# A change to a kernel

A Trainium2 kernel in raw Bass. Each change is traced through the code before it is run; then its result is given, and at the end why.

## The inputs

The reference program's inputs, by name, type and shape:

~~~text
x: float32 [16, 128, 128]
ctx_1024: float32 [16, 128, 128]
mask_BxS2_bf1: bool [16, 128]
L0_xattn_W_Q: float32 [128, 128]
L0_xattn_W_K: float32 [128, 128]
L0_xattn_W_V: float32 [128, 128]
L0_xattn_W_O: float32 [128, 128]
L0_ffn_rhs: float32 [128, 128]
L1_xattn_Wq: float32 [128, 128]
L1_xattn_bq: float32 [128]
L1_xattn_Wk: float32 [128, 128]
L1_xattn_bk: float32 [128]
L1_xattn_Wv: float32 [128, 128]
L1_xattn_bv: float32 [128]
L1_xattn_Wo: float32 [128, 128]
L1_xattn_bo: float32 [128]
L1_ffn_router_w: float32 [128, 8]
L1_ffn_w_gate: float32 [8, 128, 64]
L1_ffn_w_up: float32 [8, 128, 64]
L1_ffn_w_down: float32 [8, 64, 128]
L1_ffn_ws_gate: float32 [128, 128]
L1_ffn_ws_up: float32 [128, 128]
L1_ffn_ws_down: float32 [128, 128]
~~~

## The kernel

This version passes the check below. Parts that the changes do not touch are left out, as marked.

~~~python
from contextlib import ExitStack
import numpy as np
import concourse.bass as bass
from concourse import mybir
F32 = mybir.dt.float32
F32R = mybir.dt.float32r
BF16 = mybir.dt.bfloat16
U8 = mybir.dt.uint8
ALU = mybir.AluOpType
ACT = mybir.ActivationFunctionType
AX = mybir.AxisListType
B, S, D = 16, 128, 128
GB = 4
NG = B // GB
T = GB * S
H0, DH0 = 8, 16
H1, DH1 = 16, 8
NE, FE, FS = 8, 64, 128
NC = NE * FE // 128
NB = NC + 1
TOPK = 6
EPS = 1e-5
MAGIC = 12582912.0
INV127 = float(np.float32(1.0) / np.float32(127.0))
# ... lines 25 to 31 stand in the diff
_at = 0
for _n, _w in PACK:
    COL[_n] = (_at, _at + _w)
    _at += _w
NPACK = _at
KEPT = COL["selW"][0]
SPLITS = [COL["wo0"][0], COL["router"][0], KEPT]
# ... lines 39 to 56 stand in the diff
def bank_of(g, use):
    return (LAST_BANK_OF if is_last(g) else BANK_OF)[use]
def upto(g, use):
    bank = bank_of(g, use)
    return g * len(BANK_USES[bank]) + (LAST_USES if is_last(g) else BANK_USES)[bank].index(use) + 1
# ... lines 62 to 66 left out
def build(nc, x_d, ctx_d, mask_d, pack_d, out_d):
    with ExitStack() as stack:
        def sb(name, shape, dt=F32):
            return stack.enter_context(nc.sbuf_tensor(name, shape, dt))
        def sem(name):
            return stack.enter_context(nc.semaphore(name))
# ... lines 73 to 75 left out
        ident, mask0, mask1, maskM = const("ident"), const("mask0"), const("mask1"), const("maskM")
        down = const("down").rearrange("p (c d) -> p c d", c=NB)
        identr = sb("identr", [128, 128], F32R)
        rowM = sb("rowM", [128, GB * 4], F32R)
# ... lines 80 to 90 left out
        m8 = sb("m8", [B, S], U8)
        mf = sb("mf", [B, S])
# ... lines 93 to 97 left out
        xin, ctx = sb("xin", [128, GB, D]), sb("ctx", [128, GB, D])
        mk8 = sb("mk8", [128, GB, S], U8)
        mrow, omk, mdiag, fill = (sb(n, [128, GB, S]) for n in ("mrow", "omk", "mdiag", "fill"))
# ... lines 101 to 103 left out
        lnx = [sb(f"lnx{i}", [128, GB, D]) for i in (0, 1, 3)]
        lnx.insert(2, lnx[0])
        lnT0, ctxT, cfT = (sb(n, [128, T]) for n in ("lnT0", "ctxT", "cfT"))
        lnT2 = lnT0
        Qm0 = sb("Qm0", [128, 4, T])
        Kg0 = sb("Kg0", [128, T])
        Vm0 = sb("Vm0", [128, GB, H0, 32])
        negM0 = sb("negM0", [128, S], F32R)
        E0 = [sb(f"E0_{i}", [128, H0, S]) for i in range(2)]
        hs = sb("hs", [128, 6, S])
        hsum = [sb(f"hsum{i}", [128, S]) for i in range(2)]
        hrec = [sb(f"hrec{i}", [128, S]) for i in range(2)]
        O0T = sb("O0T", [128, T])
        x1, x2, xb, x3, y3 = (sb(n, [128, GB, D]) for n in ("x1", "x2", "xb", "x3", "y3"))
        amax, lscale, lrec = (sb(n, [128, GB]) for n in ("amax", "lscale", "lrec"))
        qz = sb("qz", [128, GB, D])
# ... lines 120 to 134 stand in the diff
        Oq = sb("Oq", [128, GB, D])
        O1T = sb("O1T", [128, T])
        T3h, T3l = sb("T3h", [128, T], F32R), sb("T3l", [128, T], F32R)
        lgs = sb("lgs", [128, T])
        tk = {n: sb(f"tk_{n}", [128, GB]) for n in ("nmax", "sum", "rec")}
        tke, tkp, rank, Wt = (sb(n, [128, GB, NE]) for n in ("tke", "tkp", "rank", "Wt"))
        ge, gt, gmix = (sb(n, [128, GB, NE, NE]) for n in ("ge", "gt", "gmix"))
        Wx = sb("Wx", [128, T], F32R)
        sg = [sb(f"sg{i}", [128, T]) for i in range(2)]
        hid = [sb(f"hid{i}", [128, T]) for i in range(2)]
        psA = stack.enter_context(nc.psum_tensor("psA", [128, 1024], F32))
        bank = {"A0": psA[:, 0:512], "A1": psA[:, 512:1024]}
        psC = stack.enter_context(nc.psum_tensor("psC", [128, 1024], F32))
        bank["C0"], bank["C1"] = psC[:, 0:512], psC[:, 512:1024]
        psE = stack.enter_context(nc.psum_tensor("psE", [128, 1024], F32))
        bank["C2"], bank["C3"] = psE[:, 0:512], psE[:, 512:1024]
        for n in ("D", "O"):
            bank[n] = stack.enter_context(nc.psum_tensor("ps" + n, [128, 512], F32))[:, :]
        def scores0(g, b):
# ... lines 154 to 159 stand in the diff
        drained = {b: sem(f"drained_{b}") for b in BANK_USES}
        s_pack = [sem(f"s_pack{i}") for i in range(4)]
        s_mask, s_x, s_ctx, s_mk, s_out = sem("s_mask"), sem("s_x"), sem("s_ctx"), sem("s_mk"), sem("s_out")
        zeroed = sem("zeroed")
        cst = {n: sem("c_" + n) for n in ("ones", "act", "mf", "psT", "mcol", "psN", "mtmp", "masks", "rq",
                                          "psR", "cb", "wlo", "whi", "vs")}
        mk = {n: sem("mk_" + n) for n in ("row", "diag", "four", "fill")}
# ... lines 167 to 173 left out
        k_written, q_written, ks1_dma = sem("k_written"), sem("q_written"), sem("ks1_dma")
# ... lines 175 to 193 left out
        def _(sp):
            def load_x(g):
                if not first_group(g):
                    sp.wait_ge(drained["A0"], upto(g - 1, "O0p"))
                sp.dma_start(xin[:], x_d[bass.ts(g, GB)].rearrange("b t d -> t b d")).then_inc(s_x, 16)
            def load_ctx(g):
                if not first_group(g):
                    sp.wait_ge(mk["row"], g)
                    sp.wait_ge(full["A0"], upto(g - 1, "cfT"))
                sp.dma_start(ctx[:], ctx_d[bass.ts(g, GB)].rearrange("b t d -> t b d")).then_inc(s_ctx, 16)
                sp.dma_start(mk8[:], mask_d[bass.ts(g, GB)].partition_broadcast(128)).then_inc(s_mk, 16)
            def keys_out(g):
                sp.wait_ge(kh1_ready, g + 1)
                sp.dma_start(k_part[0], Kh1[:].bitcast(F32)).then_inc(k_written, 16)
                sp.dma_start(k_part[2], Kh1[:].bitcast(F32)).then_inc(k_written, 16)
                sp.wait_ge(drained["A1"], upto(g, "K1"))
# ... lines 210 to 216 stand in the diff
                    sp.dma_start(q_part[part], Qh1[:].bitcast(F32)).then_inc(q_written, 16)
                sp.wait_ge(drained["A0"], upto(g, "Q1"))
                sp.dma_start(q_part[2], Ql1[:].bitcast(F32)).then_inc(q_written, 16)
            def queries_in(g, b):
# ... lines 221 to 231 stand in the diff
                sp.dma_start(out_d[bass.ts(m, GB)].rearrange("b t d -> t b d"), y3[:]).then_inc(s_out, 16)
            load_x(0)
            sp.dma_start(m8[:], mask_d).then_inc(s_mask, 16)
            at = 0
            for i, end in enumerate(SPLITS):
                sp.dma_start(pack[:, at:end], pack_d[:, at:end]).then_inc(s_pack[i], 16)
                at = end
                if i == 0:
                    load_ctx(0)
            sp.dma_start(raw[:, 0:NPACK - KEPT], pack_d[:, KEPT:]).then_inc(s_pack[3], 16)
            def stage_a(g):
                keys_out(g)
                if has_next(g):
# ... lines 245 to 251 stand in the diff
                queries_in(g, 1)
            def both(g):
                queries_in(g - 1, 2)
                queries_in(g - 1, 3)
# ... lines 256 to 261 left out
            skewed(sp, stage_a, both, stage_c)
            sp.wait_ge(s_out, 16 * NG + 1)
        @block.gpsimd
        def _(pool):
            p = nc.gpsimd
            p.memset(nhalf[:], -0.5).then_inc(zeroed, 1)
            def zero(*tensors):
                for t in tensors:
                    a = t[:]
                    p.memset(a.bitcast(F32) if a.dtype == F32R else a, 0.0).then_inc(zeroed, 1)
# ... lines 272 to 274 left out
            def masks(g):
                pool.wait_ge(mk["row"], g + 1)
                wait(pool, mk["fill"], g * GB)
                p.tensor_tensor(omk[:], ones[:].unsqueeze(1).to_broadcast([128, GB, 128]), mrow[:], ALU.subtract)
                p.tensor_tensor(mdiag[:], mrow[:], ident.unsqueeze(1).to_broadcast([128, GB, 128]),
                                ALU.mult).then_inc(mk["diag"], 1)
# ... lines 281 to 291 left out
            def bias_residual(g):
                pool.wait_ge(x2_ready, g + 1)
                pool.wait_ge(cst["cb"], 1)
                if not first_group(g):
                    pool.wait_ge(drained["C3"], upto(g - 1, "O1p1"))
                p.tensor_tensor(xb[:], x2[:], cb1[:].unsqueeze(1).to_broadcast([128, GB, D]), ALU.add).then_inc(xb_ready, 1)
            def stage_a(g):
                p.memset(ones[:], 1.0).then_inc(cst["ones"], 1)
                pool.wait_ge(zeroed, 1)
                p.memset(y3[:], 0.0).then_inc(s_out, 1)
                rstd(0, g)
                pool.wait_ge(s_pack[0], 16)
# ... lines 304 to 310 stand in the diff
                headsum(g, 3)
                zero(QS1)
                rstd(1, g)
                pool.wait_ge(s_pack[1], 16)
# ... lines 315 to 331 left out
        def _(act):
            a = nc.scalar
            def wfull(use, g):
                act.wait_ge(full[bank_of(g, use)], upto(g, use))
            def normalize(i, src, g):
                act.wait_ge(ln[i]["shift"], g + 1)
                if i == 0:
                    wait(act, full["A1"], prev(g, "lnT2"))
                elif i == 1:
                    wait(act, q_int, g)
                elif i == 2:
                    act.wait_ge(full["A0"], upto(g, "lnT0"))
                for b in range(GB // 2):
                    ins = a.activation(lnx[i][:, b], src[:, b], ACT.Identity, bias=lnnm[i][:, b:b + 1],
                                       scale=lnrs[i][:, b:b + 1])
                ins.then_inc(ln[i]["out"], 1)
            def prev(g, use):
                return 0 if first_group(g) else upto(g - 1, use)
# ... lines 350 to 367 left out
            def a1_v(g):
# ... lines 369 to 371 left out
                a.copy(dst, bank["O"].rearrange("p (n j d) -> p n j d", j=2, d=DH0)).then_inc(v0_drained, 1)
            def a2_exp(g, b):
# ... lines 374 to 377 left out
                a.activation(E0[b % 2][:].rearrange("p h q -> p (h q)"), scores0(g, b)[:, :], ACT.Exp, scale=0.25).then_inc(exp0, 1)
            def a3_o0(g):
                act.wait_ge(av0, GB * g + GB)
                wait(act, full["A0"], prev(g, "O0p"))
                a.copy(O0T[:], bank["O"]).then_inc(o0_drained, 1)
            def a3_ctx(g):
                wfull("cfT", g)
                wait(act, full["A1"], prev(g, "K1"))
                a.copy(cfT[:], bank["A0"]).then_inc(drained["A0"], 1)
            def a3_k1(g):
                wfull("K1", g)
# ... lines 389 to 394 left out
            def a3_v1(g):
                wfull("V1", g)
# ... lines 397 to 399 left out
                for b in range(GB):
                    dst = bass.AP(tensor=VS1[:].tensor, offset=b * H1 * 64,
                                  ap=[[GB * H1 * 64, 128], [4 * 64, 4], [72, 4], [1, DH1]])
                    src = bank["A0"][:, 128 * b:128 * b + 128].rearrange("p (w j d) -> p w j d", w=4, j=4)
                    ins = a.activation(dst, src, ACT.Copy, scale=mkeep4[:, b:b + 1])
                ins.then_inc(drained["A0"], 1)
            def a3_t2(g):
                wfull("lnT2", g)
                a.copy(lnT2[:], bank["A1"]).then_inc(drained["A1"], 1)
            def a3_q1(g):
                wfull("Q1", g)
                wait(act, q_written, 48 * g)
# ... lines 412 to 425 stand in the diff
                wfull(use, m)
                a.copy(OU[:, 2 * half:2 * half + 2].rearrange("p b w q -> p (b w q)"),
                       bank[BANK_OF[use]]).then_inc(drained[BANK_OF[use]], 1)
            def c2_oT(m, half):
                wfull(f"OT{half}", m)
                cols = slice(256 * half, 256 * half + 256)
                a.copy(O1T[:, cols], bank["C2"][:, cols]).then_inc(drained["C2"], 1)
            def c2_ln(m):
                normalize(3, x3, m)
            def c2_t(m):
                wfull("T3", m)
                a.copy(T3h[:], bank["C0"]).then_inc(t3h_ready, 1)
            def c2_router(m):
                wfull("lg", m)
                a.copy(lgs[0:NE, :], bank["C1"][0:NE, :]).then_inc(drained["C1"], 1)
            def c2_exp(m):
                act.wait_ge(drained["C2"], upto(m, "lgT"))
                a.activation(tke[:], tke[:], ACT.Exp).then_inc(tks["exp"], 1)
            def c2_w(m):
                wfull("WtT", m)
                a.copy(Wx[0:NE, :], bank["D"][0:NE, :]).then_inc(wxh_ready, 1)
            def c2_silu(m, i):
                wfull(f"G{i}", m)
                if i >= 2:
                    last = "U0" if i == 2 else f"W{i - 3}"
                    act.wait_ge(drained[bank_of(m, last)], upto(m, last))
                bG = bank_of(m, f"G{i}")
                a.activation(sg[i % 2][:], bank[bG], ACT.Silu).then_inc(drained[bG], 1)
            act.wait_ge(s_pack[0], 16)
            a.copy(identr[:], ident).then_inc(cst["act"], 1)
            def late_constants():
# ... lines 457 to 461 left out
                a.copy(rowM[:], const("rowM"))
                a.copy(selW[:].rearrange("p c k -> p (c k)"), raw_sel).then_inc(cst["whi"], 1)
            def stage_a(g):
                a1_ln(g)
                a1_t(g)
                act.wait_ge(zeroed, 2)
# ... lines 468 to 478 left out
                a3_km(g)
                a3_v1(g)
                normalize(2, x2, g)
                a3_t2(g)
# ... lines 483 to 506 stand in the diff
                a3_o0(g)
                c2_oT(m, 1)
                a3_k1(g)
                a3_v1(g)
# ... lines 511 to 522 left out
                c2_silu(m, 3)
                c2_silu(m, 4)
                a3_q1(g)
                warm_exp()
                if has_next(g):
# ... lines 528 to 536 stand in the diff
                c2_oT(m, 1)
                c2_ln(m)
                c2_t(m)
                c2_router(m)
                c2_exp(m)
# ... lines 542 to 548 left out
        def _(dve):
            v = nc.vector
            def wfull(use, g):
                dve.wait_ge(full[bank_of(g, use)], upto(g, use))
            def stats(i, src, g):
                for b in range(GB):
                    ins = v.bn_stats(lnst[i][:, b], src[:, b])
# ... lines 556 to 565 left out
            def shift(i, g):
                dve.wait_ge(ln[i]["rstd"], g + 1)
                v.scalar_tensor_tensor(out=lnnm[i][:], in0=lnmv[i][:, :, 0], scalar=-1.0, in1=lnrs[i][:],
                                       op0=ALU.mult, op1=ALU.mult).then_inc(ln[i]["shift"], 1)
            def normalize(i, src, g):
                shift(i, g)
                if i == 0 and not first_group(g):
                    dve.wait_ge(full["A1"], upto(g - 1, "lnT2"))
                elif i == 2:
                    dve.wait_ge(full["A0"], upto(g, "lnT0"))
                for b in range(GB // 2, GB):
                    ins = v.tensor_scalar(lnx[i][:, b], src[:, b], lnmv[i][:, b, 0:1], lnrs[i][:, b:b + 1], ALU.subtract,
                                          ALU.mult)
                ins.then_inc(ln[i]["out2"], 1)
            def a1_mask(g):
                dve.wait_ge(s_mk, 16 * g + 16)
                wait(dve, mk["diag"], g)
                v.tensor_copy(mrow[:], mk8[:]).then_inc(mk["row"], 1)
# ... lines 584 to 589 left out
            def a2_norm(g, b):
# ... lines 591 to 597 left out
                v.tensor_tensor(e[:], e[:], hrec[b % 2][:].unsqueeze(1).to_broadcast([128, H0, S]), ALU.mult).then_inc(attn0, 1)
            def a3_fill(g):
                if not first_group(g):
                    dve.wait_ge(drained["A0"], upto(g - 1, "V1"))
                    dve.wait_ge(full["A0"], upto(g - 1, "cfT"))
# ... lines 603 to 606 left out
                for b in range(GB):
                    v.scalar_tensor_tensor(out=fill[:, b], in0=omk[:, b], scalar=mfill4[:, b:b + 1], in1=mdiag[:, b],
                                           op0=ALU.mult, op1=ALU.add).then_inc(mk["fill"], 1)
            def a3_sums(g):
                if not first_group(g):
                    dve.wait_ge(full["D"], upto(g - 1, "AV23"))
                dst = bass.AP(tensor=VS1[:].tensor, offset=32, ap=[[GB * H1 * 64, 128], [H1 * 64, GB], [256, 4], [65, 4]])
                src = mkeep4[:].unsqueeze(2).unsqueeze(3).to_broadcast([128, GB, 4, 4])
                v.tensor_copy(dst, src).then_inc(ones1_ready, 1)
# ... lines 616 to 620 left out
            def a3_x1(g):
                wfull("O0p", g)
                v.tensor_tensor(x1[:], bank3("A0"), xin[:], ALU.add).then_inc(drained["A0"], 1)
            def a3_stats1(g):
                dve.wait_ge(drained["A0"], upto(g, "O0p"))
                stats(1, x1, g)
            def a3_quant(g):
                dve.wait_ge(ln[1]["out"], g + 1)
                dve.wait_ge(ln[1]["out2"], g + 1)
                v.tensor_reduce(amax[:], lnx[1][:], AX.X, ALU.max, apply_absolute_value=True).then_inc(q_amax, 1)
                dve.wait_ge(q_amax, g + 1)
                v.tensor_scalar(lscale[:], amax[:], 1e-12, INV127, ALU.max, ALU.mult).then_inc(q_scale, 1)
# ... lines 633 to 635 left out
                for b in range(GB):
                    ins = v.tensor_scalar(qz[:, b], lnx[1][:, b], lrec[:, b:b + 1], MAGIC, ALU.mult, ALU.add)
                ins.then_inc(q_int, 1)
            def a3_qT(g):
                wfull("qT", g)
                v.tensor_scalar(qT[:], bank["A1"], -MAGIC, None, ALU.add).then_inc(drained["A1"], 1)
            def a3_x2(g):
                wfull("qmm", g)
                for b in range(GB):
                    ins = v.scalar_tensor_tensor(out=qres[:, b], in0=bank3("A0")[:, b], scalar=lscale[:, b:b + 1],
                                                 in1=rscale[:], op0=ALU.mult, op1=ALU.mult)
                ins.then_inc(drained["A0"], 1)
                dve.wait_ge(drained["A0"], upto(g, "qmm"))
# ... lines 649 to 653 left out
            def a3_q1(g):
                dve.wait_ge(qh1_ready, g + 1)
                wait(dve, q_written, 48 * g)
                v.scalar_tensor_tensor(out=Ql1[:], in0=bank["A0"], scalar=const("bq1"), in1=Qh1[:].bitcast(F32),
                                       op0=ALU.add, op1=ALU.subtract).then_inc(drained["A0"], 1)
            def b_max(m, p):
                use = f"max{p}"
                wfull(use, m)
                v.tensor_reduce(negM1[:, 8 * p:8 * p + 8], pair_of(m, p)[:, :].rearrange("p (j k) -> p j k", j=8), AX.X,
                                ALU.max, negate=True).then_inc(drained[bank_of(m, use)], 1)
# ... lines 664 to 676 stand in the diff
                ps = bank[BANK_OF[use]].rearrange("p (n c) -> p n c", n=8)
                v.reciprocal(Rq[:, half], ps[:, :, 32:36]).then_inc(rec1, 1)
                dve.wait_ge(rec1, 2 * m + half + 1)
                out = Oq[:, 2 * half:2 * half + 2].rearrange("p b (n j d) -> p (b n) j d", j=4, d=DH1)
                v.tensor_tensor(out, ps[:, :, 0:32].rearrange("p n (j d) -> p n j d", j=4),
                                Rq[:, half].unsqueeze(3).to_broadcast([128, 8, 4, DH1]),
                                ALU.mult).then_inc(drained[BANK_OF[use]], 1)
            def c2_x3(m, half):
                use = f"O1p{half}"
                wfull(use, m)
                dve.wait_ge(xb_ready, m + 1)
                pair = slice(2 * half, 2 * half + 2)
                v.tensor_tensor(x3[:, pair], bank3("C3")[:, pair], xb[:, pair], ALU.add).then_inc(drained["C3"], 1)
                dve.wait_ge(drained["C3"], upto(m, use))
                for b in (2 * half, 2 * half + 1):
                    ins = v.bn_stats(lnst[3][:, b], x3[:, b])
                ins.then_inc(ln[3]["stats"], 1)
                if half:
                    dve.wait_ge(ln[3]["stats"], 2 * m + 2)
                    aggregate(3, m)
            def c2_t(m):
                dve.wait_ge(t3h_ready, m + 1)
                v.tensor_tensor(T3l[:], bank["C0"], T3h[:].bitcast(F32), ALU.subtract).then_inc(drained["C0"], 1)
            def c2_soft(m):
                wfull("lgT", m)
                lg = bank3("C2")[:, :, 0:NE]
                v.tensor_reduce(tk["nmax"][:], lg, AX.X, ALU.max, negate=True).then_inc(tks["max"], 1)
                dve.wait_ge(tks["max"], m + 1)
                v.tensor_tensor(tke[:], lg, tk["nmax"][:].unsqueeze(2).to_broadcast([128, GB, NE]), ALU.add)\
                    .then_inc(drained["C2"], 1)
            def c2_topk(m):
                dve.wait_ge(tks["exp"], m + 1)
                v.tensor_reduce(tk["sum"][:], tke[:], AX.X, ALU.add).then_inc(tks["sum"], 1)
# ... lines 710 to 712 left out
                v.tensor_tensor(tkp[:], tke[:], tk["rec"][:].unsqueeze(2).to_broadcast([128, GB, NE]), ALU.mult)\
                    .then_inc(tks["p"], 1)
                dve.wait_ge(tks["p"], m + 1)
                pj = tkp[:].unsqueeze(2).to_broadcast([128, GB, NE, NE])
# ... lines 717 to 719 left out
            def c2_keep(m):
                dve.wait_ge(tks["ge"], m + 1)
                tri = const("tri").rearrange("p (i j) -> p i j", i=NE).unsqueeze(1).to_broadcast([128, GB, NE, NE])
                v.tensor_tensor(gmix[:], ge[:], tri, ALU.mult).then_inc(tks["mix"], 1)
# ... lines 724 to 726 left out
                v.tensor_reduce(rank[:], gt[:], AX.X, ALU.add).then_inc(tks["rank"], 1)
                dve.wait_ge(tks["rank"], m + 1)
                v.scalar_tensor_tensor(out=Wt[:], in0=rank[:], scalar=TOPK - 0.5, in1=tkp[:], op0=ALU.is_lt,
                                       op1=ALU.mult).then_inc(tks["w"], 1)
            def c2_w(m):
                dve.wait_ge(wxh_ready, m + 1)
                v.tensor_tensor(Wx[32:32 + NE, :], bank["D"][0:NE, :], Wx[0:NE, :].bitcast(F32),
                                ALU.subtract).then_inc(drained["D"], 1)
            def c2_hidden(m, i):
                bG, bU = bank_of(m, f"G{i}"), bank_of(m, f"U{i}")
                dve.wait_ge(drained[bG], upto(m, f"G{i}"))
                wfull(f"U{i}", m)
                if i == 0:
                    v.tensor_tensor(hid[0][:], sg[0][:], bank[bU], ALU.mult).then_inc(drained[bU], 1)
                else:
                    v.tensor_tensor(sg[i % 2][:], sg[i % 2][:], bank[bU], ALU.mult).then_inc(drained[bU], 1)
            def c2_weigh(m, i):
                n, bU = NB * m + i, bank_of(m, f"U{i}")
                wfull(f"W{i - 1}", m)
                dve.wait_ge(drained[bU], upto(m, f"U{i}"))
                if i >= 2:
                    dve.wait_ge(down_done, n - 1)
                v.tensor_tensor(hid[i % 2][:], sg[i % 2][:], bank["D"], ALU.mult).then_inc(drained["D"], 1)
            def c2_out(m):
                dve.wait_ge(down_done, NB * m + NB)
                dve.wait_ge(s_out, 16 * m + 1)
                v.tensor_tensor(y3[:], bank3("O"), x3[:], ALU.add).then_inc(y_drained, 1)
            def setup():
# ... lines 755 to 757 left out
                v.tensor_copy(mcol[:], bank["C0"][:, 0:B]).then_inc(cst["mcol"], 1)
                dve.wait_ge(cst["psN"], 1)
                dve.wait_ge(cst["mcol"], 1)
                v.tensor_scalar(mtmp[:, 0], bank["C1"][:, 0:B], 1.0, None, ALU.max).then_inc(cst["mtmp"], 1)
                v.tensor_scalar(mtmp[:, 2], bank["C1"][:, 0:B], 0.5, None, ALU.is_lt).then_inc(cst["mtmp"], 1)
# ... lines 763 to 766 left out
                v.tensor_tensor(mfill[:], mcol[:], mtmp[:, 1], ALU.mult).then_inc(cst["masks"], 1)
                dve.wait_ge(cst["masks"], 2)
            def setup2():
                dve.wait_ge(s_pack[1], 16)
                v.tensor_reduce(rtmp[:, 0:1], const("rhsT"), AX.X, ALU.max, apply_absolute_value=True).then_inc(cst["rq"], 1)
                dve.wait_ge(cst["rq"], 1)
                v.tensor_scalar(rtmp[:, 1:2], rtmp[:, 0:1], 1e-12, INV127, ALU.max, ALU.mult).then_inc(cst["rq"], 1)
# ... lines 774 to 776 left out
                v.tensor_scalar(rq[:, 0], const("rhsT"), rtmp[:, 2:3], MAGIC, ALU.mult, ALU.add).then_inc(cst["rq"], 1)
                v.tensor_copy(rq[:, 1], rtmp[:, 1:2].to_broadcast([128, 128])).then_inc(cst["rq"], 1)
                dve.wait_ge(s_out, 1)
                v.tensor_copy(y3[:, 0], const("bv1").to_broadcast([128, 128])).then_inc(cst["rq"], 1)
            def setup2_end():
                dve.wait_ge(cst["psR"], 1)
                v.tensor_scalar(rhsq[:], bank["C2"][:, 0:128], -MAGIC, None, ALU.add)
                v.tensor_copy(rscale[:], bank["C2"][:, 128:256])
                v.tensor_tensor(cb1[:], bank["C2"][:, 256:384], const("bo1"), ALU.add).then_inc(cst["cb"], 1)
# ... lines 786 to 795 left out
            def stage_a(g):
# ... lines 797 to 819 left out
                a3_quant(g)
                a3_qT(g)
                a3_x2(g)
                a3_stats2(g)
# ... lines 824 to 830 stand in the diff
                def maxima(begin, end):
                    for p in range(begin, end):
                        b_max(m, p)
                a1_mask(g)
# ... lines 835 to 903 left out
        def _(pe):
            t = nc.tensor
            def claim(use, g):
                bk = bank_of(g, use)
                if bk in ("A0", "A1") or (LAST_USES if is_last(g) else BANK_USES)[bk].index(use) > 0:
                    wait(pe, drained[bk], upto(g, use) - 1)
                return bank[bk]
            def done(ins, use, g=None):
                ins.then_inc(full[bank_of(g, use)], 1)
            def wdrained(use, g):
                pe.wait_ge(drained[bank_of(g, use)], upto(g, use))
# ... lines 915 to 928 left out
            def a1_p(g):
                wdrained("lnT0", g)
                project("Q0", const("wq0"), lnT0[:], g)
                wdrained("ctxT", g)
# ... lines 933 to 939 left out
            def a2_scores(g, b):
                n = GB * g + b
                if b == 0:
                    pe.wait_ge(drained["A0"], upto(g, "Q0"))
                    pe.wait_ge(drained["A1"], upto(g, "K0"))
# ... lines 945 to 950 left out
                cols = slice(128 * b, 128 * b + 128)
                for k in range(2):
                    half = slice(64 * k, 64 * k + 64)
# ... lines 954 to 963 left out
            def a2_av(g, b):
# ... lines 965 to 968 left out
                cols = slice(128 * b, 128 * b + 128)
# ... lines 970 to 981 left out
            def a3_k1(g):
                wdrained("cfT", g)
                project("K1", const("wk1"), cfT[:], g)
            def a3_v1(g):
# ... lines 986 to 989 left out
                done(ins, "V1")
            def a3_o0(g):
                pe.wait_ge(o0_drained, g + 1)
                ps = claim("O0p", g)
# ... lines 994 to 996 left out
                done(ins, "O0p")
# ... lines 998 to 1000 left out
            def a3_qmm(g):
                wdrained("qT", g)
                ps = claim("qmm", g)
                for b in range(GB):
                    ins = t.matmul(ps[:, 128 * b:128 * b + 128], qT[:, 128 * b:128 * b + 128], rhsq[:], start=True, stop=True)
                done(ins, "qmm")
# ... lines 1007 to 1010 left out
            def a3_q1(g):
                wdrained("lnT2", g)
                project("Q1", const("wq1"), lnT2[:], g)
            def b_scores(m, p):
                b, half = divmod(p, 2)
                cols = slice(128 * b, 128 * b + 128)
                if p == 0:
                    pe.wait_ge(qh1_ready, m + 1)
                    pe.wait_ge(km1_ready, 4 * m + 4)
                claim(f"max{p}", m)
                for k in range(2):
                    r = slice(64 * half + 32 * k, 64 * half + 32 * k + 32)
                    ins = t.matmul(pair_of(m, p)[:, 512 * k:512 * k + 512], Qh1[r, cols], Km1[r, :, cols], start=True, stop=True)
                done(ins, f"max{p}", m)
            def b_turn(m, b=None):
                for p in (6, 7) if b is None else (2 * b + 1,):
# ... lines 1027 to 1050 stand in the diff
                    wdrained("V1", m)
                if b % 2 == 0:
                    claim(use, m)
                for w in range(2):
                    cols = slice(256 * (b % 2) + 128 * w, 256 * (b % 2) + 128 * w + 128)
                    for j in range(4):
# ... lines 1057 to 1063 stand in the diff
                    ins.then_inc(av_even, 1)
            def c2_back(m, half):
                wdrained(("AV01", "AV23")[half], m)
                use = f"TO{half}"
                ps = claim(use, m)
                for n in range(4):
                    ins = t.transpose(ps[:, 128 * n:128 * n + 128], OU[:, 2 * half + n // 2, n % 2], ident)
                done(ins, use)
            def c2_oT(m, half):
                wdrained(f"TO{half}", m)
                ps = claim(f"OT{half}", m)
                for b in (2 * half, 2 * half + 1):
                    ins = t.transpose(ps[:, 128 * b:128 * b + 128], Oq[:, b], ident)
                done(ins, f"OT{half}")
            def c2_o(m, half):
                wdrained(f"OT{half}", m)
                ps = claim(f"O1p{half}", m)
                for b in (2 * half, 2 * half + 1):
                    ins = t.matmul(ps[:, 128 * b:128 * b + 128], O1T[:, 128 * b:128 * b + 128], const("wo1"),
                                   start=True, stop=True)
                done(ins, f"O1p{half}")
            def c2_t(m):
                pe.wait_ge(ln[3]["out"], m + 1)
                pe.wait_ge(ln[3]["out2"], m + 1)
                turn("T3", lnx[3], m)
# ... lines 1089 to 1092 left out
            def c2_router(m):
                wdrained("T3", m)
                ps = claim("lg", m)
                done(split_product(ps[0:NE, :], routerH[:], routerL[:]), "lg")
            def c2_lgT(m):
                wdrained("lg", m)
                ps = claim("lgT", m)
                for b in range(GB):
                    ins = t.transpose(ps[:, 128 * b:128 * b + 128], lgs[:, 128 * b:128 * b + 128], ident)
                done(ins, "lgT")
            def c2_wT(m):
                pe.wait_ge(tks["w"], m + 1)
                ps = claim("WtT", m)
                for b in range(GB):
                    ins = t.transpose(ps[0:NE, 128 * b:128 * b + 128], Wt[:, b], ident)
                done(ins, "WtT")
# ... lines 1109 to 1114 left out
            def c2_w(m, i):
                if i == 1:
                    wdrained("WtT", m)
                ps = claim(f"W{i - 1}", m)
                done(t.matmul(ps, selW[:, i - 1], Wx[:], start=True, stop=True), f"W{i - 1}")
            def c2_down(m, i):
                c = (i - 1) % NB
                if i == 0:
                    wdrained("U0", m)
                    pe.wait_ge(o0_drained, min(m + 2, NG) if isinstance(m, int) else m + 2)
                else:
                    wdrained(f"W{i - 1}", m)
# ... lines 1127 to 1130 left out
            def setup():
                pe.wait_ge(s_pack[0], 16)
                pe.wait_ge(cst["mf"], 1)
                t.transpose(bank["C0"][:, 0:B], mf[:], ident[0:B, 0:B]).then_inc(cst["psT"], 1)
                pe.wait_ge(cst["mcol"], 1)
                pe.wait_ge(cst["ones"], 1)
                t.matmul(bank["C1"][:, 0:B], ones[:], mcol[:], start=True, stop=True).then_inc(cst["psN"], 1)
            def setup2():
                pe.wait_ge(cst["rq"], 6)
                t.transpose(bank["C2"][:, 0:128], rq[:, 0], ident)
                t.transpose(bank["C2"][:, 128:256], rq[:, 1], ident)
                t.matmul(bank["C2"][:, 256:384], y3[:, 0], const("wo1"), start=True, stop=True).then_inc(cst["psR"], 1)
# ... lines 1143 to 1174 left out
                c2_down(m, i)
            def both(g):
                m = g - 1
                def maxima(begin, end):
# ... lines 1179 to 1186 stand in the diff
                a2_scores(g, 0)
                maxima(4, 7)
                a2_bias(g, 0)
                maxima(7, 8)
# ... lines 1191 to 1214 stand in the diff
                c2_o(m, 0)
                a2_av(g, GB - 1)
                c2_back(m, 1)
                c2_oT(m, 1)
                a3_o0(g)
# ... lines 1220 to 1245 left out
                if has_next(g):
                    a1(g + 1)
            def stage_c(m):
                b_scores(m, 0)
# ... lines 1250 to 1265 stand in the diff
                c2_back(m, 1)
                c2_oT(m, 1)
                c2_o(m, 1)
                c2_t(m)
                c2_router(m)
# ... lines 1271 to 1286 left out
def kernel(x, ctx_1024, mask_BxS2_bf1, L0_xattn_W_Q, L0_xattn_W_K, L0_xattn_W_V, L0_xattn_W_O, L0_ffn_rhs,
# ... lines 1288 to 1291 left out
    def arr(a):
        return np.asarray(a)
    def experts_in(w, ws):
        return np.concatenate([arr(w).transpose(1, 0, 2).reshape(D, NE * FE), arr(ws)], axis=1)
    def experts_out(w, ws):
        return np.concatenate([arr(w).reshape(NC, 128, D), arr(ws)[None]], axis=0).transpose(1, 0, 2).reshape(128, NB * D)
    p = np.arange(128)
    j4 = np.arange(4)
    e8 = np.arange(NE)
    f = np.float32
    parts = {
        "ident": np.eye(128, dtype=f),
        "wq0": arr(L0_xattn_W_Q).T, "wk0": arr(L0_xattn_W_K).T,
        "wv01": np.concatenate([arr(L0_xattn_W_V).T, arr(L1_xattn_Wv).T], axis=1),
        "mask0": (p[:, None] // DH0 % 4 == j4).astype(f), "mask1": (p[:, None] // DH1 % 4 == j4).astype(f),
        "bq1": arr(L1_xattn_bq)[:, None], "bk1": arr(L1_xattn_bk)[:, None], "bv1": arr(L1_xattn_bv)[:, None],
# ... lines 1308 to 1319 stand in the diff
    arrays = {
        "x": np.ascontiguousarray(arr(x)),
        "ctx": np.ascontiguousarray(arr(ctx_1024)),
        "mask": np.ascontiguousarray(arr(mask_BxS2_bf1)).view(np.uint8),
        "pack": np.ascontiguousarray(np.concatenate([parts[n] for n, _ in PACK], axis=1)),
    }
    nc = bacc.Bacc("TRN2", target_bir_lowering=False, num_devices=1)
    ins = [nc.dram_tensor("in_" + n, arrays[n].shape, mybir.dt.from_np(arrays[n].dtype), kind="ExternalInput").ap() for n in _INS]
    out = nc.dram_tensor("out", (B, S, D), F32, kind="ExternalOutput").ap()
# ... lines 1329 to 1331 left out
~~~

## The check

Each version is built for the chip and then run in the instruction-level simulator with its race detector on. The run must end, and the outputs must be finite and agree with the reference within bounds. A version can fail by a data race, a semaphore race, a deadlock, NaN or inf, wrong values, a read of memory that it has not written, or a refusal by the build. The simulator fills memory that was never written with NaN and refuses most reads of bytes that still belong to an earlier tile.

## Change 1, to the kernel above

~~~diff
--- before.py
+++ after.py
@@ -25,7 +25,7 @@
 SCALE1 = float(np.float32(1.0) / np.sqrt(np.float32(DH1)))
 PACK = [("ident", 128), ("wq0", 128), ("wk0", 128), ("wv01", 256), ("mask0", 4), ("mask1", 4),
         ("bq1", 1), ("bk1", 1), ("bv1", 1), ("wo0", 128), ("rhsT", 128), ("wq1", 128), ("wk1", 128), ("wo1", 128),
-        ("bo1", 128), ("maskM", 4), ("tri", 64), ("rowM", GB * 4),
+        ("bo1", 128), ("maskM", 2), ("tri", 64), ("rowM", GB * 4),
         ("router", 8), ("down", NB * 128),
         ("selW", NC * 128), ("gate", NB * 128), ("up", NB * 128)]
 COL = {}
@@ -39,18 +39,20 @@
 BANK_USES = {
     "A0": ["lnT0", "Q0", "cfT", "O0p", "V1", "qmm", "Q1"],
     "A1": ["ctxT", "K0", "K1", "qT", "lnT2"],
-    "C0": [f"max{p}" for p in range(0, 8, 2)] + [f"s{u}" for u in range(0, 16, 3)] + ["T3", "G0", "G2", "G4"],
-    "C1": [f"s{u}" for u in range(1, 16, 3)] + ["TO1", "lg", "G1", "G3"],
-    "C2": [f"max{p}" for p in range(1, 8, 2)] + [f"s{u}" for u in range(2, 16, 3)] + ["OT0", "OT1", "lgT", "U0", "U2", "U4"],
-    "C3": ["AV01", "TO0", "O1p0", "O1p1", "U1", "U3"],
-    "D": ["MT", "AV23", "WtT", "W0", "W1", "W2", "W3"],
+    "C0": [f"max{p}" for p in range(0, 8, 2)] + [f"s{v}" for v in range(0, 8, 2)] + ["T3", "G0", "G2", "G4"],
+    "C1": ["TO0", "TO1", "lg", "G1", "G3"],
+    "C2": [f"max{p}" for p in range(1, 8, 2)] + [f"s{v}" for v in range(1, 8, 2)] + ["OT0", "OT1", "lgT", "U0", "U2", "U4"],
+    "C3": ["O1p0", "O1p1", "U1", "U3"],
+    "D": ["MT", "AV01", "AV23", "WtT", "W0", "W1", "W2", "W3"],
+    "O": [],
 }
 LAST_USES = {bank: [use for use in uses if use[:3] != "max"] for bank, uses in BANK_USES.items()}
 LAST_USES["A0"] += [f"max{p}" for p in range(8)]
 for _use, _from, _to in (("G2", "C0", "A0"), ("U2", "C2", "A1")):
     LAST_USES[_from].remove(_use)
     LAST_USES[_to].append(_use)
-LAST_USES["D"][:1] = [f"MT{b}" for b in range(GB)]
+LAST_USES["D"].remove("MT")
+LAST_USES["O"] += [f"MT{b}" for b in range(GB)]
 BANK_OF, LAST_BANK_OF = ({use: bank for bank, uses in table.items() for use in uses} for table in (BANK_USES, LAST_USES))
 def is_last(g):
     return isinstance(g, int) and g == NG - 1
@@ -120,15 +122,15 @@
         qT = sb("qT", [128, T], BF16)
         qres = qz
         Kh1, Kl1, Qh1, Ql1 = (sb(n, [128, T], F32R) for n in ("Kh1", "Kl1", "Qh1", "Ql1"))
-        KS1 = sb("KS1", [96, 4, T], F32R)
-        QS1 = sb("QS1", [96, 2, 4, 4, S], F32R)
+        KS1 = sb("KS1", [128, 4, T], F32R)
+        QS1 = sb("QS1", [128, 2, 4, 2, S], F32R)
         Km1 = sb("Km1", [128, 4, T], F32R)
         VS1 = sb("VS1", [128, GB, H1, 64])
-        negM1 = sb("negM1", [128, 128])
+        negM1 = sb("negM1", [128, 64])
         pause, warm = sb("pause", [128, 1]), sb("warm", [128, 1])
-        MX = sb("MX", [128, 4, S], F32R)
-        E1 = [sb(f"E1_{i}", [128, 4, 4, S]) for i in range(2)]
-        raw = E1[1][:].rearrange("p g j q -> p (g j q)")
+        MX = sb("MX", [128, 2, S], F32R)
+        E1 = [sb(f"E1_{i}", [128, 2, 2, 2, 2, S]) for i in range(2)]
+        raw = E1[1][:].rearrange("p w h k j q -> p (w h k j q)")
         raw_sel, raw_gu = raw[:, 0:NC * 128], raw[:, NC * 128:(NC + 2 * NB) * 128]
         OU = sb("OU", [128, GB, 2, S])
         Rq = sb("Rq", [128, 2, 8, 4])
@@ -154,6 +156,8 @@
             return psC if first_group(g) and b % 2 else psA
         def pair_of(m, p):
             return psA if is_last(m) else (psC, psE)[p % 2]
+        def scores1(v):
+            return (psC, psE)[v % 2]
         k_stack, q_stack = (nc.dram_tensor(n, (3 * D, T), F32).ap() for n in ("k_stack", "q_stack"))
         k_part, q_part = (a.rearrange("(p s) t -> s p t", s=3) for a in (k_stack, q_stack))
         full = {b: sem(f"full_{b}") for b in BANK_USES}
@@ -210,7 +214,9 @@
                 sp.dma_start(k_part[1], Kl1[:].bitcast(F32)).then_inc(k_written, 16)
             def keys_in(g):
                 sp.wait_ge(k_written, 48 * g + 48)
-                sp.dma_start(KS1[:].bitcast(F32), k_stack.rearrange("(w r) t -> r w t", w=4)).then_inc(ks1_dma, 16)
+                src = k_stack.rearrange("(w h r) t -> h r w t", w=4, h=2)
+                for h in range(2):
+                    sp.dma_start(KS1[64 * h:64 * h + 48].bitcast(F32), src[h]).then_inc(ks1_dma, 16)
             def queries_out(g):
                 sp.wait_ge(qh1_ready, g + 1)
                 for part in range(2):
@@ -221,11 +227,12 @@
                 if b == 0:
                     sp.wait_ge(q_written, 48 * g + 48)
                 if b >= 2:
-                    use = f"s{4 * b - 5}"
+                    use = f"s{2 * b - 3}"
                     sp.wait_ge(full[BANK_OF[use]], upto(g, use))
                 src = q_stack.rearrange("(w j r) t -> j r w t", w=4, j=4)
                 for j in range(4):
-                    sp.dma_start(QS1[24 * j:24 * j + 24, b % 2, :, j].bitcast(F32),
+                    row = 64 * (j // 2) + 24 * (j % 2)
+                    sp.dma_start(QS1[row:row + 24, b % 2, :, j % 2].bitcast(F32),
                                  src[j][:, :, 128 * b:128 * b + 128]).then_inc(qs1_dma[b % 2], 16)
             def store(m):
                 sp.wait_ge(y_drained, m + 1)
@@ -245,7 +252,7 @@
                     load_ctx(g + 1)
                     load_x(g + 1)
                 if first_group(g):
-                    sp.wait_ge(zeroed, 7)
+                    sp.wait_ge(zeroed, 5)
                 queries_out(g)
                 keys_in(g)
                 queries_in(g, 0)
@@ -304,7 +311,7 @@
                 zero(Vm0)
                 masks(g)
                 pool.wait_ge(cst["ones"], 1)
-                zero(negM1, MX, lgs, Wx)
+                zero(lgs, Wx)
                 headsum(g, 0)
                 headsum(g, 1)
                 headsum(g, 2)
@@ -412,14 +419,14 @@
                 a.activation(Qh1[:], bank["A0"], ACT.Identity, bias=const("bq1")).then_inc(qh1_ready, 1)
             def warm_exp():
                 a.activation(warm[:], ident[:, 0:1], ACT.Exp)
-            def c1_exp(m, u):
-                use = f"s{u}"
+            def c1_exp(m, v):
+                use = f"s{v}"
                 wfull(use, m)
-                if u == 8:
+                if v == 4:
                     act.wait_ge(av_even, 2 * m + 1)
-                elif u == 12:
-                    act.wait_ge(full["C3"], upto(m, "AV01"))
-                a.activation(E1[u // 4 % 2][:, u % 4].rearrange("p j q -> p (j q)"), bank[BANK_OF[use]], ACT.Exp,
+                elif v == 6:
+                    act.wait_ge(full["D"], upto(m, "AV01"))
+                a.activation(E1[v // 2 % 2][:, v % 2].rearrange("p h k j q -> p (h k j q)"), scores1(v)[:, :], ACT.Exp,
                              scale=SCALE1).then_inc(drained[BANK_OF[use]], 1)
             def c1_out(m, half):
                 use = ("AV01", "AV23")[half]
@@ -483,24 +490,24 @@
                 a3_q1(g)
                 a1_ln(g + 1)
                 a1_t(g + 1)
-                act.wait_ge(zeroed, 7)
+                act.wait_ge(zeroed, 5)
             def both(g):
                 m = g - 1
                 def exps(begin, end):
-                    for u in range(begin, end):
-                        c1_exp(m, u)
+                    for v in range(begin, end):
+                        c1_exp(m, v)
                 a1_q(g)
                 a1_k(g)
                 a2_exp(g, 0)
                 a2_exp(g, 1)
                 a1_v(g)
-                exps(0, 4)
+                exps(0, 2)
                 a2_exp(g, 2)
-                exps(4, 10)
+                exps(2, 5)
                 a2_exp(g, 3)
-                exps(10, 13)
+                exps(5, 6)
                 c1_out(m, 0)
-                exps(13, 16)
+                exps(6, 8)
                 c2_oT(m, 0)
                 a3_ctx(g)
                 c1_out(m, 1)
@@ -528,9 +535,9 @@
                     a1_ln(g + 1)
                     a1_t(g + 1)
             def stage_c(m):
-                for u in range(16):
-                    c1_exp(m, u)
-                    if u == 11:
+                for v in range(8):
+                    c1_exp(m, v)
+                    if v == 5:
                         c1_out(m, 0)
                 c2_oT(m, 0)
                 c1_out(m, 1)
@@ -664,13 +671,15 @@
             def b_mx(m, b=None):
                 if b is None:
                     wfull("MT", m)
+                    src = bank["D"]
                 else:
                     wfull(f"MT{b}", m)
                     if b > 0:
-                        wfull(f"s{4 * b - 1}", m)
-                src = bank["D"][0:64, 0:128].unsqueeze(1).to_broadcast([64, 4, 128])
-                v.tensor_tensor(MX[0:64], src, maskM[0:64].unsqueeze(2).to_broadcast([64, 4, 128]),
-                                ALU.mult).then_inc(drained["D"], 1)
+                        wfull(f"s{2 * b - 1}", m)
+                    src = bank["O"]
+                v.tensor_tensor(MX[:], src[:, 0:128].unsqueeze(1).to_broadcast([128, 2, 128]),
+                                maskM.unsqueeze(2).to_broadcast([128, 2, 128]),
+                                ALU.mult).then_inc(drained["D" if b is None else "O"], 1)
             def c2_rec(m, half):
                 use = f"TO{half}"
                 wfull(use, m)
@@ -824,7 +833,7 @@
                 a1_stats(g + 1)
                 normalize(2, x2, g)
                 normalize(0, xin, g + 1)
-                dve.wait_ge(zeroed, 7)
+                dve.wait_ge(zeroed, 5)
                 a3_q1(g)
             def both(g):
                 m = g - 1
@@ -1027,24 +1036,34 @@
                     wdrained(f"max{p}", m)
                 use = "MT" if b is None else f"MT{b}"
                 ps = claim(use, m)
-                done(t.transpose(ps[:, 0:128], negM1[:], ident), use, m)
-            def c1_scores(m, u):
-                b, G = divmod(u, 4)
+                done(t.transpose(ps[:, 0:128], negM1[:].unsqueeze(1).to_broadcast([128, 2, 64]), ident), use, m)
+            def c1_scores(m, v):
+                b, w = divmod(v, 2)
                 cols = slice(128 * b, 128 * b + 128)
-                if u == 0:
-                    pe.wait_ge(ks1_dma, 16 * m + 16)
+                if v == 0:
+                    pe.wait_ge(ks1_dma, 32 * m + 32)
                     if not is_last(m):
                         wdrained("MT", m)
-                if G == 0:
+                if w == 0:
                     if is_last(m):
                         wdrained(f"MT{b}", m)
                     pe.wait_ge(qs1_dma[b % 2], 128 * m + 64 * (b // 2) + 64)
-                ps = claim(f"s{u}", m)
-                t.matmul(ps, KS1[:, G, cols], QS1[:, b % 2, G].rearrange("r j q -> r (j q)"), start=True, stop=False)
-                done(t.matmul(ps, rowM[:, u:u + 1].to_broadcast([128, 128]), MX[:].rearrange("p j q -> p (j q)"), start=False, stop=True), f"s{u}")
+                claim(f"s{v}", m)
+                ps = scores1(v)
+                for k in range(2):
+                    G = 2 * w + k
+                    u = 4 * b + G
+                    for h in range(2):
+                        t.matmul(ps[:, 512 * h + 256 * k:512 * h + 256 * k + 256], KS1[64 * h:64 * h + 48, G, cols],
+                                 QS1[64 * h:64 * h + 48, b % 2, G].rearrange("r j q -> r (j q)"), start=True, stop=False)
+                    for h in range(2):
+                        r = slice(64 * h, 64 * h + 64)
+                        ins = t.matmul(ps[:, 512 * h + 256 * k:512 * h + 256 * k + 256], rowM[r, u:u + 1].to_broadcast([64, 128]),
+                                       MX[r].rearrange("p j q -> p (j q)"), start=False, stop=True)
+                done(ins, f"s{v}")
             def c1_av(m, b):
-                for u in range(4 * b + 1, 4 * b + 4):
-                    wdrained(f"s{u}", m)
+                for v in (2 * b, 2 * b + 1):
+                    wdrained(f"s{v}", m)
                 use = ("AV01", "AV23")[b // 2]
                 if b == 0:
                     pe.wait_ge(ones1_ready, m + 1)
@@ -1057,7 +1076,8 @@
                         for k in range(2):
                             G = 2 * w + k
                             ins = t.matmul(bank[BANK_OF[use]][64 * k:64 * k + 64, cols], VS1[:, b, 4 * G + j, :],
-                                           E1[b % 2][:, G, j, :], start=(j == 0), stop=(j == 3), tile_position=(0, 64 * k))
+                                           E1[b % 2][:, w, j // 2, k, j % 2, :], start=(j == 0), stop=(j == 3),
+                                           tile_position=(0, 64 * k))
                 if b % 2:
                     done(ins, use)
                 else:
@@ -1179,8 +1199,8 @@
                     for p in range(begin, end):
                         b_scores(m, p)
                 def scores(begin, end):
-                    for u in range(begin, end):
-                        c1_scores(m, u)
+                    for v in range(begin, end):
+                        c1_scores(m, v)
                 a1_p(g)
                 maxima(0, 4)
                 a1_v(g)
@@ -1191,24 +1211,23 @@
                 a2_scores(g, 1)
                 b_turn(m)
                 a2_bias(g, 1)
-                scores(0, 3)
+                scores(0, 2)
                 a2_scores(g, 2)
-                scores(3, 5)
+                scores(2, 3)
                 a2_av(g, 0)
-                scores(5, 6)
                 a2_bias(g, 2)
                 c1_av(m, 0)
-                scores(6, 8)
+                scores(3, 4)
                 a2_scores(g, 3)
                 a2_av(g, 1)
-                scores(8, 10)
+                scores(4, 5)
                 a2_bias(g, 3)
-                scores(10, 12)
+                scores(5, 6)
                 c1_av(m, 1)
                 a2_av(g, 2)
-                scores(12, 16)
+                scores(6, 8)
+                c1_av(m, 2)
                 c2_back(m, 0)
-                c1_av(m, 2)
                 c2_oT(m, 0)
                 a3_ctx(g)
                 c1_av(m, GB - 1)
@@ -1250,16 +1269,16 @@
                 b_scores(m, 1)
                 b_turn(m, 0)
                 for b in range(GB):
-                    for u in range(4 * b, 4 * b + 4):
-                        if b + 1 < GB and u % 2 == 0:
-                            b_scores(m, u // 2 + 2)
-                        c1_scores(m, u)
+                    for v in range(2 * b, 2 * b + 2):
+                        if b + 1 < GB:
+                            b_scores(m, v + 2)
+                        c1_scores(m, v)
                     if b + 1 < GB:
                         b_turn(m, b + 1)
                     if b in (1, 2):
                         c1_av(m, b - 1)
+                c1_av(m, 2)
                 c2_back(m, 0)
-                c1_av(m, 2)
                 c2_oT(m, 0)
                 c1_av(m, GB - 1)
                 c2_o(m, 0)
@@ -1308,12 +1327,12 @@
         "wo0": arr(L0_xattn_W_O).T, "rhsT": arr(L0_ffn_rhs).T,
         "wq1": arr(L1_xattn_Wq).T, "wk1": arr(L1_xattn_Wk).T, "wo1": arr(L1_xattn_Wo).T,
         "bo1": np.broadcast_to(arr(L1_xattn_bo), (128, D)),
-        "maskM": (p[:, None] % 4 == j4).astype(f),
+        "maskM": (p[:, None] % 4 == 2 * (p[:, None] // 64) + np.arange(2)).astype(f),
         "tri": np.broadcast_to((e8[None, :] < e8[:, None]).astype(f).reshape(1, NE * NE), (128, NE * NE)),
         "router": arr(L1_ffn_router_w),
         "gate": experts_in(L1_ffn_w_gate, L1_ffn_ws_gate), "up": experts_in(L1_ffn_w_up, L1_ffn_ws_up),
         "down": experts_out(L1_ffn_w_down, L1_ffn_ws_down),
-        "rowM": (p[:, None] // 4 == np.arange(4 * GB)).astype(f),
+        "rowM": (p[:, None] % 64 // 4 == np.arange(4 * GB)).astype(f),
         "selW": ((p[:, None, None] % 32 == 2 * np.arange(NC)[None, :, None] + (p // FE)[None, None, :])
                  & (p[:, None, None] < 64)).astype(f).reshape(128, -1),
     }
~~~

### Trace

1. Hunks in order.
- `PACK`: `maskM` narrows from 4 to 2 columns.
- `BANK_USES`: score uses become `s0..s7`, even in C0 and odd in C2. TO0 moves to C1 as its first entry, AV01 moves to D, and C3 keeps O1p0, O1p1, U1, U3. O gets an entry, with MT0..MT3 for the last group.
- SBUF: KS1 and QS1 go to 128 rows, negM1 to 64 columns, MX to [128, 2, S]. E1 is reshaped to [128, 2, 2, 2, 2, S].
- `scores1(v)`: psC or psE, two banks each.
- `keys_in`: two DMAs. `queries_in`: rows 64*(j//2)+24*(j%2), wait on `s{2b-3}`.
- `zeroed` thresholds go from 7 to 5. negM1 and MX leave `zero`.
- `c1_exp`: one activation over 1024 columns, waits at v = 4 and v = 6. ACT order is rewritten.
- `b_mx`: whole MX, source D or O. PE: `b_turn`, `c1_scores`, `c1_av`, and the order in `both` and `stage_c`, with `c2_back(m, 0)` now after `c1_av(m, 2)`.
- Host: `maskM` and `rowM` values.

2. Zero counts. Old increments: nhalf, Vm0, negM1, MX, lgs, Wx, QS1 = 7. New: nhalf, Vm0, lgs, Wx, QS1 = 5. This matches `wait_ge(zeroed, 5)` on SP, ACT and DVE.

3. Are negM1 and MX read anywhere unwritten? `b_max` writes columns 8p..8p+7. In `both`, p = 0..7 fills all 64, and `b_turn(m)` waits for max6 and max7. The last group turns after only p = 0, 1, but by then earlier groups have filled negM1. `b_mx` writes all 128 rows of MX before any score reads it.

4. Bias mapping. The transpose of negM1 repeated twice puts column c at rows c and c+64. Column 8p+4k+j equals 4u+j with u = 4b+G. `rowM` selects `p % 64 // 4 == u`, and `maskM` selects `p % 4 == 2*(p//64) + i`, which is head j = 2h+i. Half h of the scores then takes heads 2h and 2h+1, matching `E1[..., j // 2, k, j % 2, :]`. Values agree.

5. DMA shapes. k_stack has 384 rows = 4*2*48, and `KS1[64*h:64*h+48]` takes 48. q_stack is 4*4*24; j = 0..3 lands at rows 0, 24, 64, 88, so the halves are 0..47 and 64..111. The matmuls read exactly those. Block-diagonal zeros in QS1 come from `zero(QS1)`. `ks1_dma` rises by 32 a group, and PE waits for `32 * m + 32`. For b = 2 the wait is on s1 and for b = 3 on s3, the last readers of the two QS1 slots.

6. Could the two row tiles collide in one bank? The Trainium skill (PSUM page) warns that TensorE writes from different row tiles of one tiling mode into one bank and quadrant collide. Half h writes columns 512*h.., so h = 0 and h = 1 use different banks. The 64-row bias matmul stays in the same row tile as its half. Within a bank, the k = 0 group is closed before k = 1 starts, so clearing the bits destroys no open sum.

7. E1 reuse: v = 4, 5 overwrite E1[0] after `av_even` reaches 2m+1, set by b = 0. v = 6, 7 overwrite E1[1] after `full["D"]` for AV01, set at b = 1. Both hold. E1[1] has 2048 columns; raw needs 4*128 + 2*5*128 = 1792.

8. Now the second bank of each score tile. `claim(f"s{v}", m)` and the exp's `drained[BANK_OF[use]]` count only C0 or C2, while the data also covers C1 or C3. Between scores this is enough: s6 claims C0 after s4 is drained, s7 claims C2 after s5. What protects C1 and C3 when their own uses start?

9. C3 first: O1p0 has index 0, so its claim waits for nothing. But `c2_o(m, 0)` waits for OT0 to drain, and OT0 in C2 has index above 0, so its claim waited for the drain of s7. The s7 exp is therefore finished before O1p0 writes C3. Closed.

10. C1: TO0 has index 0 in `"C1": ["TO0", "TO1", ...]`. In `claim`, `bk in ("A0", "A1")` is false and `index(use) > 0` is false, so there is no wait. `c2_back(m, 0)` has one other wait, `wdrained("AV01", m)`, on `drained["D"]`.

11. Who increments that? ACT does, in `c1_out(m, 0)`. ACT order in `both` is `exps(5, 6)`, `c1_out(m, 0)`, `exps(6, 8)`. The increment thus comes before exp s6 is issued, and says nothing of it.

12. PE order in `both` for a middle group: `scores(5, 6)`, `c1_av(m, 1)`, `a2_av(g, 2)`, `scores(6, 8)`, `c1_av(m, 2)`, `c2_back(m, 0)`. s6 writes psC[:, 0:1024], that is C0 and C1. s7 claims only the drain of s5. Does `c1_av(m, 2)` wait for exp s6? Its loop is `for v in (2 * b, 2 * b + 1)`: v = 4 and 5. Its AV23 claim on D waits only for AV01 to drain. So no PE wait after s6 covers the drain of s6.

13. Then `t.transpose(ps[:, 128 * n:128 * n + 128], OU...)` writes all 512 columns of C1. Meanwhile ACT's exp s6 reads `scores1(6)[:, :]`, the same C1 half, after `full["C0"]` for s6. Chain from exp s6 to TO0: none. Its only signal is `drained["C0"]`, which PE next needs at `c1_av(m, 3)` or T3. OT0's claim reaches s7, but it follows TO0.

14. Could another engine close it? The DVE reader of TO0 waits on `full["C1"]`, which is after the write. The bodies of `c1_av`, `c2_back` and `claim` are printed, as is this stretch of `both`, so no left-out line stands between s6 and TO0.

15. `stage_c` repeats it. At b = 3 PE issues s6 and s7, then `c1_av(m, 2)`, then `c2_back(m, 0)`. ACT does `c1_out(m, 0)` after v = 5, then v = 6. Same missing edge.

16. Would the matmuls of `c1_av(m, 2)` give exp s6 enough time? Perhaps: then the values are right, but the accesses are still unordered. The PSUM page of the Trainium skill says two engines on one bank and quadrant are not arbitrated and must be guarded by semaphore. A detector of unordered accesses has a conflict to report.

17. Other places. MT0 in O for the last group claims without a wait, yet follows `wdrained("max1")`, incremented by DVE; the DVE order against `c2_out` is in left-out lines. The transpose source with the repeated dimension is [128, 2, 64] against an output [128, 128]. Both have 128 elements per partition; whether the builder wants equal ranks is not shown.

18. Ranking: the missing edge between exp s6 reading C1 and TO0 writing C1 exists on every schedule, first in the first `both` stage. Values, counts and bank placement otherwise agree. A build refusal of the repeated transpose source is a smaller risk. The forecast is a data race on bank C1.

Verdict before the run: it fails with a data race (chance of passing: 8 in 100).

### Result

The version was refused by the build.

~~~text
AssertionError: matmul: the stationary operand (lhsT) lowers to [[64, 128], [0, 2], [1, 64]], which must be a [K, M] pattern with exactly one free dimension (got 3 dims including the partition dim); slice or rearrange lhsT so its free dims merge (the compiler back end: "RHS AP can only have one free dimension")
  line 1304, in _: skewed(pe, stage_a, both, stage_c)
  line 192, in skewed: both(g)
  line 1212, in both: b_turn(m)
  line 1039, in b_turn: done(t.transpose(ps[:, 0:128], negM1[:].unsqueeze(1).to_broadcast([128, 2, 64]), ident), use, m)
~~~

## Trying a fix

The message rejects the transpose in `b_turn(m)`. Its source `negM1[:].unsqueeze(1).to_broadcast([128, 2, 64])` becomes the stationary operand [[64, 128], [0, 2], [1, 64]]: 128 partitions, then a step-0 repeat of 2 and 64 columns, which cannot merge into one free dimension. Narrowing `negM1` to 64 columns brought this in; step 17 saw the pattern but asked only about ranks. The repair can put the 64 turned columns on both PSUM halves. Two identity matmuls, each with a plain [128, 64] stationary operand, do so in the form `c1_av` already uses, and `negM1` and `b_max` stay. No other printed stationary operand has two free dimensions. Steps 10 to 15 also hold: TO0 enters C1 unordered with exp s6, so `c2_back(m, 0)` gains that wait.

~~~diff
--- before.py
+++ after.py
@@ -1037,5 +1037,8 @@
                 use = "MT" if b is None else f"MT{b}"
                 ps = claim(use, m)
-                done(t.transpose(ps[:, 0:128], negM1[:].unsqueeze(1).to_broadcast([128, 2, 64]), ident), use, m)
+                for h in range(2):
+                    ins = t.matmul(ps[64 * h:64 * h + 64, 0:128], negM1[:], ident, start=True, stop=True,
+                                   tile_position=(0, 64 * h))
+                done(ins, use, m)
             def c1_scores(m, v):
                 b, w = divmod(v, 2)
@@ -1084,4 +1087,6 @@
                     ins.then_inc(av_even, 1)
             def c2_back(m, half):
+                if half == 0:
+                    wdrained("s6", m)
                 wdrained(("AV01", "AV23")[half], m)
                 use = f"TO{half}"
~~~

Both stationary operands have one free dimension, and the 64-row outputs at rows 0 and 64 fill the 128 rows that `b_mx` reads. One increment follows the second matmul, so counts stay. The wait for s6 orders its exp before TO0 and cannot deadlock: PE has issued s6, and ACT needs only AV01 before it. Risks are a mask wait in left-out lines still on old counts, or another unordered access that the refusal hid. Chance of passing: 77 in 100.

The patched version passed the check.

The run confirms that the build accepts the two identity matmuls and that the outputs agree with the reference; it says little of the bias values, since a shift common to all keys of a query and head cancels when `c2_rec` divides by the sums. The patched version was not run on a chip. The patch cures both faults, though neither hunk was tested alone. It replaces one transpose by two matmuls, and the overlap of TO0 with exp s6 that it removes was itself the second fault. The forecast's "ACT needs only AV01 before it" is false: in `both`, `a2_exp(g, 3)`, s4 and s5 also precede s6, all fed by earlier PE work. Its mask wait was a guess at left-out lines.

## Why change 1 failed

The deciding rule comes from the message: a matmul's stationary operand must be a [K, M] pattern with exactly one free dimension, and a transpose passes its data as that operand. Before the change, `negM1[:]` was a plain [128, 128] tile with contiguous columns, so its transpose met the rule.

The C1 fault rests on the rule of step 16: two engines on one PSUM bank and quadrant need a semaphore between them. Before the change TO0 stood in C3.

The trace in hindsight. Step 17 fell short. It reached the repeated source but compared only element counts ("128 elements per partition") and left the rank open, although the steps could be written out from `[128, 64]` and `to_broadcast([128, 2, 64])`. Step 4 had already accepted the values without asking whether the operand was legal. Step 18 then ranked refusal as "a smaller risk", though a refusal at build comes before any race is seen. The printed `rowM[r, u:u + 1].to_broadcast([64, 128])` is a useful contrast: it repeats along a single free dimension.

The second fault, steps 10 to 15, follows from the code, but no run showed that race: the failing version was never built, and the patched version already carries the wait on s6 in `c2_back`. The deciding steps that hold are 10 to 13 and 15.

To carry over. When a change feeds a broadcast or reshaped view to a transpose or as a matmul's stationary operand, write out its [step, count] pairs and check that the free dimensions merge into one; equal element counts do not show it.
